# A change to a kernel

A Trainium2 kernel in raw Bass. Each change is traced through the code before it is run; then its result is given, and at the end why.

## The inputs

From the reference program:

~~~python
kernel_name = 'mk_gnn_resnorm_d4_gnn_r8_4d13f4'
~~~

The reference program's inputs, by name, type and shape:

~~~text
x: float32 [6250, 128]
src: int32 [100000]
dst: int32 [100000]
edge_attr_128: float32 [100000, 128]
edge_type_4: int32 [100000]
L0_gnn_W: float32 [4, 128, 128]
L0_gnn_att_vectors: float32 [5, 4, 64]
L0_gnn_confounder_probs: float32 [5]
L0_gnn_edge_importance: float32 [4]
L0_gnn_bias: float32 [128]
L1_gnn_Ws: float32 [3, 128, 128]
L1_gnn_Wd: float32 [3, 128, 128]
L1_gnn_att_s: float32 [3, 4, 32]
L1_gnn_att_d: float32 [3, 4, 32]
L1_gnn_b: float32 [3, 128]
L2_gnn_u: float32 [1, 64]
L2_gnn_w1a: float32 [256, 256]
L2_gnn_b1a: float32 [256]
L2_gnn_w1b: float32 [256, 256]
L2_gnn_b1b: float32 [256]
L2_gnn_w1c: float32 [256, 256]
L2_gnn_b1c: float32 [256]
L2_gnn_w2a: float32 [384, 256]
L2_gnn_b2a: float32 [256]
L2_gnn_w2b: float32 [256, 128]
L2_gnn_b2b: float32 [128]
L3_gnn_weight: float32 [128, 128]
~~~

## The kernel

This version passes the check below. Parts that the changes do not touch are left out, as marked.

~~~python
import concourse.bass as bass
from concourse import mybir
from contextlib import ExitStack
P = 128
N, E, D = 6250, 100000, 128
NT = -(-N // P)
NTP = NT + 1
NPAD = NTP * P
EC = -(-E // P)
EPAD = EC * P
H, C, K5, T4 = 4, 32, 5, 4
S = 4
B = 4
U = 2 * B
# ... lines 15 to 22 left out
CLS = 10
HALF = 17
A0, A1 = D + H * K5, D + H
HID = 256
def gnn(nc, x, src, dst, windows, edge_windows, W0, W0T, attI, attJ, probs, importance, bias0,
        Ws, WsT, Wd, WdT, attS, attD, bias1, w1a, b1a, w1b, b1b, w1c, b1c, w2a, b2a, w2b, b2b,
        w3T, out):
    fp32, bf16, i32, u32 = mybir.dt.float32, mybir.dt.bfloat16, mybir.dt.int32, mybir.dt.uint32
    ALU, ACT, AX = mybir.AluOpType, mybir.ActivationFunctionType, mybir.AxisListType
    ds = bass.ds
    V, A, PE, G = nc.vector, nc.scalar, nc.tensor, nc.gpsimd
# ... lines 34 to 39 left out
    tab0_d = dram("table_layer0", [NPAD, T4 * A0], fp32)
# ... lines 41 to 46 left out
    with top:
        def sb(name, shape, dt=fp32, ctx=top):
            return ctx.enter_context(nc.sbuf_tensor(name, shape, dt))
# ... lines 50 to 52 left out
        def sem(name):
            live.append(nc.alloc_semaphore(name=name))
            return live[-1]
# ... lines 56 to 66 left out
        xr = sb("xr", [P, NTP, D])
        ident = sb("ident", [P, P])
        identb = sb("identb", [P, P], bf16)
        nid = sb("nid", [P, NTP], i32)
# ... lines 71 to 80 left out
        with ExitStack() as ph:
            e32 = [sb(f"e32_{w}", [P, EC], i32, ph) for w in "ds"]
            part = [[sb(f"part_{w}{q}", [P, EC], i32, ph) for q in "lh"] for w in "ds"]
            lo = [sb(f"lo_{w}", [P, EC], bf16, ph) for w in "ds"]
            hi = [sb(f"hi_{w}", [P, EC], bf16, ph) for w in "ds"]
# ... lines 86 to 144 left out
            def _(sp):
                for w, e in enumerate((dst, src)):
                    sp.dma_start(e32[w][:, :], e).then_inc(edges_in[w], 16)
                sp.wait_ge(consts, 1)
                for s in range(S):
                    for r in range(NPAD // P):
                        sp.dma_start(sum_d[s][r * P:(r + 1) * P, :], zeros[:, 0:D]).then_inc(zeroed, 16)
                sp.wait_ge(perm_out, 16 * NT)
                sp.dma_start(permrec[:, 0:NT, :],
                             perm_d[0:NT * P, :].rearrange("(j p) w -> p j w", p=P)).then_inc(perm_in, 16)
                sp.wait_ge(items_ok, 1)
                sp.dma_start(item_d.rearrange("(p c) w -> p c w", p=P), items[:, :, :]).then_inc(items_out, 16)
                sp.wait_ge(items_out, 16)
                sp.wait_ge(zeroed, 16 * S * (NPAD // P))
            @block.gpsimd
            def _(pool):
                G.memset(zeros[:, :], 0.0).then_inc(consts, 1)
                G.memset(cones[:, :], 1.0).then_inc(cst2, 1)
                G.memset(zerob[:, :], 0.0).then_inc(cst2, 1)
                G.memset(ones[:, :], 1.0).then_inc(cst2, 1)
                G.memset(ident[:, :], 0.0).then_inc(cst2, 1)
                G.memset(strict[:, :], 0.0).then_inc(cst2, 1)
                G.memset(lower[:, :], 1.0).then_inc(cst2, 1)
# ... lines 168 to 176 left out
                G.iota(nnum[:, :], [[P, NT]], base=0, channel_multiplier=1).then_inc(cst2, 1)
# ... lines 178 to 188 left out
                for j in range(NT):
                    G.indirect_dma_start(out=perm_d, out_offset=bass.IndirectOffsetOnAxis(ap=ranki[:, j:j + 1], axis=0),
                                         in_=noderec[:, j, :], in_offset=None).then_inc(perm_out, 16)
                pool.wait_ge(perm_ok, 1)
                G.partition_all_reduce(dmax[:, :], degI[:, :], P, bass.bass_isa.ReduceOp.max).then_inc(dmax_ok, 1)
            @block.vector
            def _(dve):
# ... lines 196 to 243 left out
                for q in range(CL // CLS):
                    dve.wait_ge(cls_cnt, q + 1)
                    for w, t in enumerate((behind, of_cls)):
                        last = V.tensor_copy(flat(t[:, q * CLS:(q + 1) * CLS, :]), cnt[q % 2][w][:, 0:CLS * NT])
                    last.then_inc(cls_use, 1)
# ... lines 249 to 296 left out
            def _(pe):
                for c in counted:
                    pe.sem_inc(c, 1)
                pe.wait_ge(cst2, 16)
                for w in range(2):
                    PE.matmul(hist[w][:, 0:NT], zerob[:, :], zerob[:, 0:NT], start=True, stop=False)
                    with pe.Fori(0, STEPS) as i:
                        for v in range(2):
                            pe.wait_ge(onehot[v], i + 1 + w * STEPS)
                            for t in range(HALF):
                                last = PE.matmul(hist[w][:, 0:NT], oneL[v][:, t, :], oneH[v][:, t, :],
                                                 start=False, stop=False)
                            last.then_inc(counted[v], 1)
                    last = PE.matmul(hist[w][:, 0:NT], zerob[:, :], zerob[:, 0:NT], start=False, stop=True)
                last.then_inc(hist_done, 1)
                pe.wait_ge(degs, 1)
                PE.matmul(pre[:, 0:NT], strict[:, :], degIn[:, :], start=True, stop=True)
                PE.matmul(pre[:, NT:2 * NT], ones[:, :], degIn[:, :], start=True, stop=True).then_inc(prefix, 1)
                pe.wait_ge(cls_ok, 1)
                for q in range(CL // CLS):
# ... lines 317 to 320 left out
                    PE.matmul(cnt[q % 2][1][:, 0:CLS * NT], onesb[:, :], c, start=True, stop=True).then_inc(cls_cnt, 1)
        def turns(eng):
            return eng.value_load(trips[0:1, 0:1], min_val=1, max_val=GMAX // U - 3)
        with ExitStack() as ph:
# ... lines 325 to 354 left out
            def serve(eng, b, gate):
                def fetch(i):
# ... lines 357 to 360 left out
                    eng.sem_inc(gate, 1)
# ... lines 362 to 378 left out
                eng.sem_inc(gate, 1)
            @block.sync
            def _(sp):
                serve(sp, 0, gate3)
            @block.scalar
            def _(act):
                serve(act, 1, gate2)
            @block.gpsimd
            def _(pool):
                n = turns(pool) + 1
                with pool.Fori(0, n) as i:
                    for b in range(2):
                        pool.wait_ge(win_ok[b], i + 1)
                        pool.sem_inc(gate, 1)
                        for u in range(B):
                            G.indirect_dma_start(out=we[b][:, u, :], out_offset=None, in_=windows,
                                                 in_offset=bass.IndirectOffsetOnAxis(ap=win[b][:, u:u + 1], axis=0)
                                                 ).then_inc(win_in[b], 16)
            @block.vector
            def _(dve):
# ... lines 399 to 404 left out
                for c in jk_used:
                    dve.sem_inc(c, 1)
# ... lines 407 to 445 left out
                with dve.Fori(0, n) as i:
# ... lines 447 to 452 left out
        rhs0i = sb("rhs0i", [P, T4, H * K5])
        rhs1 = sb("rhs1", [P, 3, D + 2 * H])
# ... lines 455 to 457 left out
        with ExitStack() as ph:
# ... lines 459 to 461 left out
            aI = sb("aI", [P, H * K5], fp32, ph)
            aJ = sb("aJ", [P, H * K5], fp32, ph)
            aS = sb("aS", [P, 3, H], fp32, ph)
            aD = sb("aD", [P, 3, H], fp32, ph)
            pk = sb("pk", [P, K5], fp32, ph)
            sm = sb("sm", [P, 2], fp32, ph)
# ... lines 468 to 474 stand in the diff
            block = ph.enter_context(nc.Block())
            @block.sync
            def _(sp):
                sp.dma_start(pk[:, :], probs.partition_broadcast(P)).then_inc(probs_in, 16)
                for to, frm in ((wT[:, :, :], W0T), (wsT[:, :, :], WsT), (wdT[:, :, :], WdT),
                                (aI[:, :], attI), (aJ[:, :], attJ), (aS[:, :, :], attS), (aD[:, :, :], attD),
                                (rhs0[:, :, 0:D], W0), (rhs1[:, :, 0:D], Ws),
                                (impt[:, :], importance.partition_broadcast(P)),
                                (bias[:, 0, :], bias0.partition_broadcast(P)),
# ... lines 484 to 496 stand in the diff
                for t in range(T4):
                    PE.matmul(wps[:, t * 40:t * 40 + 20], wT[:, t, :], aJ[:, :], start=True, stop=True)
                    PE.matmul(wps[:, t * 40 + 20:t * 40 + 40], wT[:, t, :], aI[:, :], start=True, stop=True)
                for l in range(3):
                    PE.matmul(wps[:, 160 + 8 * l:164 + 8 * l], wsT[:, l, :], aS[:, l, :], start=True, stop=True)
                    last = PE.matmul(wps[:, 164 + 8 * l:168 + 8 * l], wdT[:, l, :], aD[:, l, :], start=True, stop=True)
                last.then_inc(wp, 1)
            @block.scalar
            def _(act):
                act.wait_ge(mx, 1)
                A.activation(soft[:, :], pk[:, :], ACT.Exp).then_inc(ex, 1)
            @block.vector
            def _(dve):
# ... lines 510 to 517 left out
                dve.drain()
                V.tensor_scalar(soft[:, :], soft[:, :], sm[:, 1:2], None, ALU.mult)
                dve.wait_ge(wp, 1)
                v = wps[:, 0:160].rearrange("p (t w) -> p t w", t=T4)
# ... lines 522 to 528 stand in the diff
                tps = [pb(f"tps_{tag}{v}", [P, 512], fp32, ph) for v in range(2)]
                banks = max(p[0] for p in pieces) + 1
                mps = [[pb(f"mps_{tag}{v}{b}", [P, 512], fp32, ph) for b in range(banks)] for v in range(2)]
                fetched = sem(f"tile_copied_{tag}")
                turned = sem(f"tile_transposed_{tag}")
                stored = sem(f"transpose_stored_{tag}")
# ... lines 535 to 540 stand in the diff
                    for c in (stored,):
                        act.sem_inc(c, 1)
# ... lines 543 to 548 stand in the diff
                            act.wait_ge(turned, i * 2 + v + 2)
                            act.wait_ge(mult, i * 2 + 1)
                            A.activation(ht[v][:, :], tps[v][:, 0:P], ACT.Copy).then_inc(stored, 1)
                @block.tensor
                def _(pe):
                    for c in (turned, mult):
                        pe.sem_inc(c, 1)
                    with pe.Fori(0, NTP // 2) as i:
                        for v in range(2):
                            pe.wait_ge(fetched, i * 2 + v + 1)
                            pe.wait_ge(stored, i * 2 + 1)
                            PE.transpose(tps[v][:, 0:P], hc[v][:, :], ident[:, :]).then_inc(turned, 1)
                        for v in range(2):
                            pe.wait_ge(stored, i * 2 + v + 2)
                            pe.wait_ge(staged, i * 2 + 1)
                            for b, a, z, op, _ in pieces:
                                last = PE.matmul(mps[v][b][:, a:z], ht[v][:, :], op, start=True, stop=True)
                            last.then_inc(mult, 1)
                @block.vector
                def _(dve):
                    for c in (staged,):
                        dve.sem_inc(c, 1)
                    with dve.Fori(0, NTP // 2) as i:
                        for v in range(2):
                            dve.wait_ge(mult, i * 2 + v + 2)
                            for b, a, z, _, to in pieces:
                                for lo_, hi_, dest in to:
                                    last = V.tensor_copy(dest(i * 2 + v), mps[v][b][:, lo_:hi_])
# ... lines 577 to 582 stand in the diff
                            ap=nid[:, j:j + 1].bitcast(u32), axis=0), in_=stage[:, j, :], in_offset=None
                        ).then_inc(rows_out, 16)
                    pool.wait_ge(rows_out, 16 * NTP)
        def attention(tag, T, table, own, acc, g, prod, zt):
            L = T * H
            ZW = H * K5 if T > 1 else H
            OW = T * ZW
            with ExitStack() as ph:
                rec = [sb(f"rec_{tag}{b}", [P, B, REC], i32, ph) for b in range(2)]
                if T > 1:
                    idx = [sb(f"idx_{tag}{b}", [P, B, S], i32, ph) for b in range(2)]
                    mask = [sb(f"mask_{tag}{b}", [P, B * S, T], fp32, ph) for b in range(2)]
                    al = sb(f"al_{tag}", [P, B * S, H], fp32, ph)
# ... lines 596 to 600 left out
                item_max = sb(f"item_max_{tag}", [P, L, B + 1], fp32, ph)
                run_max = sb(f"run_max_{tag}", [P, L, B + 1], fp32, ph)
                shrink_arg = sb(f"shrink_arg_{tag}", [P, 2, L, B + 1], fp32, ph)
# ... lines 604 to 609 stand in the diff
                own_in = [sem(f"own_in_{tag}{b}") for b in range(2)]
                rec_read = [sem(f"rec_read_by_vector_{tag}{b}") for b in range(2)]
                gathered = [sem(f"gathered_{tag}{b}") for b in range(2)]
# ... lines 613 to 618 left out
                summed = sem(f"products_summed_{tag}")
# ... lines 620 to 623 left out
                NREC = 3 if T > 1 else 1
                ahead = T > 1
                block = ph.enter_context(nc.Block())
                @block.sync
                def _(sp):
                    def fetch(i, b):
                        g0 = i * U + b * B
                        sp.wait_ge(rec_read[b], i + 1)
                        sp.dma_start(rec[b][:, :, :], rec_d[ds(g0, B), :, :].rearrange("u p w -> p u w")
                                     ).then_inc(rec_in[b], 16)
                        if T > 1:
                            sp.dma_start(idx[b][:, :, :], rec0_d[ds(g0, B), :, 0:S].rearrange("u p w -> p u w")
                                         ).then_inc(rec_in[b], 16)
                            sp.dma_start(mask[b][:, :, :].rearrange("p (u s) t -> p u (s t)", u=B),
                                         rec0_d[ds(g0, B), :, S:S + S * T].rearrange("u p w -> p u w").bitcast(fp32)
                                         ).then_inc(rec_in[b], 16)
                        sp.wait_ge(rec_in[b], (i + 1) * 16 * NREC)
                        sp.sem_inc(gate_s, 1)
# ... lines 642 to 652 left out
                def _(pool):
                    def gather(i, b):
                        pool.wait_ge(rec_in[b], (i + 1) * 16 * NREC)
                        for u in range(B):
                            pool.wait_ge(prods, (i * 2 + b) * B + u + 1)
                            pool.sem_inc(gate_p, 1)
                            for s in range(S):
                                at = (idx[b][:, u, s:s + 1] if T > 1 else
                                      rec[b][:, u, R_SRC + s:R_SRC + s + 1]).bitcast(u32)
                                G.indirect_dma_start(out=g[b][:, u, s, :], out_offset=None, in_=table,
                                                     in_offset=bass.IndirectOffsetOnAxis(ap=at, axis=0)
# ... lines 664 to 671 left out
                def _(act):
                    def exps(k, b):
                        act.wait_ge(scored, k + 1)
                        A.activation(sc[b][:, :, :, :], sc[b][:, :, :, :], ACT.Exp).then_inc(weighed, 1)
                        act.wait_ge(shr_arg, k + 1)
                        A.activation(shrink[b][:, :, :, :], shrink_arg[:, :, :, :], ACT.Exp).then_inc(shr_ok, 1)
                    def keep(j, z, total):
                        to = acc[:, ds(j, 1), :].rearrange("p a (l c) -> p (a l) c", c=C + 1)
                        A.activation(to[:, :, C], z, ACT.Copy)
                        A.activation(to[:, :, 0:C], total[:, 0:T * D].rearrange("p (l c) -> p l c", c=C),
                                     ACT.Copy).then_inc(kept, 1)
                    act.sem_inc(kept, 2 * B)
                    act.sem_inc(tiles_read, 2)
                    act.sem_inc(shr_ok, 1)
# ... lines 686 to 688 left out
                    with act.Fori(0, n) as i:
                        for b in range(2):
# ... lines 691 to 696 left out
                            A.drain().then_inc(tiles_read, 1)
                            act.wait_ge(z_ok, k + 1)
                            for u in range(B):
                                act.wait_ge(carried, k * B + u + 1)
# ... lines 701 to 712 stand in the diff
                            for u in range(B):
# ... lines 714 to 720 stand in the diff
                                          start=False, stop=True).then_inc(summed, 1)
                @block.vector
                def _(dve):
                    def scores(i, b):
# ... lines 725 to 728 left out
                        if T > 1:
                            for u in range(B):
                                V.tensor_tensor(zt[:, u, :, :].rearrange("p s (t w) -> p s t w", t=T),
                                                bc(ob[b][:, u, :].rearrange("p (t w) -> p t w", t=T), 1, S),
                                                bc(mask[b][:, u * S:(u + 1) * S, :], 3, ZW), ALU.add)
                            dve.drain()
                            V.tensor_reduce(z[:, :, :, :].rearrange("p u s w -> p (u s) w"),
                                            zt[:, :, :, :].rearrange("p u s (t w) -> p (u s) w t", t=T), AX.X, ALU.max)
                            dve.drain()
                        dve.wait_ge(gathered[b], (i + 1) * 16 * S * B)
                        if T > 1:
# ... lines 740 to 746 left out
                        if T > 1:
# ... lines 748 to 752 left out
                            V.tensor_tensor(sc[b][:, :, :, :].rearrange("p u s (t h) -> p (u s) t h", t=T),
                                            bc(al[:, :, :], 2, T), bc(mask[b][:, :, :], 3, H), ALU.add)
                        else:
                            V.tensor_tensor(sc[b][:, :, :, :], z[:, :, :, :],
                                            bc(rec[b][:, :, R_ANY:R_ANY + S].bitcast(fp32), 3, H), ALU.add)
# ... lines 758 to 768 left out
                    def maxima(k, b):
# ... lines 770 to 774 left out
                        V.tensor_tensor(shrink_arg[:, 1, :, 1:B + 1], item_max[:, :, 1:B + 1], run_max[:, :, 1:B + 1],
                                        ALU.subtract)
                        V.tensor_tensor(shrink_arg[:, 0, :, 1:B + 1], run_max[:, :, 0:B], lift[:, :, 1:B + 1], ALU.add)
                        dve.drain()
# ... lines 779 to 799 stand in the diff
                                        bc(shrink[b][:, 0, :, u + 1], 2, C), ALU.mult).then_inc(carried, 1)
                    def weights(k, b):
                        dve.wait_ge(weighed, k + 1)
                        dve.wait_ge(shr_ok, k + 2)
# ... lines 804 to 815 left out
                    for c in rec_read:
                        dve.sem_inc(c, 1)
                    dve.sem_inc(prods, 2 * B)
# ... lines 819 to 824 left out
                    V.memset(sums[1][B - 1][:, :], 0.0)
# ... lines 826 to 829 left out
                    with dve.Fori(0, n) as i:
                        for b in range(2):
                            k = i * 2 + b
                            if not ahead:
                                scores(i, b)
                                maxima(k, b)
                            weights(k, b)
# ... lines 837 to 850 stand in the diff
            root = sem(f"root_{tag}")
            def vector(dve):
                V.tensor_reduce(mean, v, AX.X, ALU.add)
                dve.drain()
# ... lines 855 to 868 left out
            def scalar(act):
                act.wait_ge(half, 1)
                A.activation(var, var, ACT.Sqrt).then_inc(root, 1)
            return vector, scalar
        with ExitStack() as att:
            SUMS0 = NTP * T4 * H * (C + 1)
            ROOM0 = NTP * T4 * A0
            big = sb("big", [P, max(ROOM0, SUMS0 + U * S * A0)], fp32, att)
            own1 = sb("own_layer1", [P, NTP, H], fp32, att)
# ... lines 878 to 880 left out
            stage0 = big[:, 0:ROOM0].rearrange("p (j w) -> p j w", j=NTP)
# ... lines 882 to 889 left out
            def scratch(T):
                hf = flat(h[:, :, :])
                n = S * T * D
                prod = [hf[:, v * n:(v + 1) * n].rearrange("p (s w) -> p s w", s=S) for v in range(2)]
                zt = hf[:, 2 * n:2 * n + B * S * T4 * H * K5].rearrange(
                    "p (u s w) -> p u s w", u=B, s=S) if T > 1 else None
                return prod, zt
            def at0(a, z):
                return lambda t: flat(stage0[:, ds(t, 1), a:z])
            r0 = flat(rhs0[:, :, :])
            own0 = flat(h[:, :, :])[:, 0:NTP * T4 * H * K5].rearrange("p (j w) -> p j w", j=NTP)
            node_table("L0", xr, rhs0,
                       [(0, 0, W2, r0[:, 0:W2], [(0, W2, at0(0, W2))]),
# ... lines 903 to 909 stand in the diff
                def _(sp):
                    sp.dma_start(own0_d, own0).then_inc(own_out, 16)
                    sp.wait_ge(own_out, 16)
                @block.vector
                def _(dve):
                    V.tensor_tensor(xr[:, :, :], xr[:, :, :], bc(bias[:, 0, :], 1, NTP), ALU.add)
                    dve.drain()
                    V.tensor_tensor(xr[:, :, :], xr[:, :, :], stage0[:, :, 0:D], ALU.add)
            L0 = T4 * H
# ... lines 919 to 923 left out
            attention("L0", T4, tab0_d.rearrange("n (t w) -> (n t) w", t=T4), own0_d, acc0, g0, *scratch(T4))
            ln_v, ln_s = normalised(xr[:, :, :], h[:, :, :], mean[:, :], var[:, :], "L0")
            with nc.Block() as block:
                @block.vector
                def _(dve):
# ... lines 929 to 934 left out
                    for t in range(T4):
                        V.tensor_scalar(srun[:, :, t * H:(t + 1) * H], srun[:, :, t * H:(t + 1) * H],
# ... lines 937 to 948 left out
                def _(act):
                    ln_s(act)
# ... lines 951 to 989 left out
                        def _(act):
                            ln_s(act)
                fresh_semaphores()
        with ExitStack() as mlp:
# ... lines 994 to 1005 left out
            with nc.Block() as block:
                @block.sync
                def _(sp):
                    for to, frm in ((w1[:, :, :], w1a), (w2[:, :, :], w1b), (w3[:, :, :], w1c), (w4[:, :, :], w2a),
                                    (w5[:, :, :], w2b), (ba[:, :], b1a), (bb[:, :], b1b),
                                    (bcr[:, :], b1c.partition_broadcast(P)), (b4[:, :], b2a.partition_broadcast(P)),
                                    (b5[:, :], b2b.partition_broadcast(P))):
                        sp.dma_start(to, frm).then_inc(wm_in, 16)
                    sp.wait_ge(wm_in, 160)
# ... lines 1015 to 1018 left out
            with ExitStack() as ph:
# ... lines 1020 to 1039 left out
                turned = sem("edges_transposed_m")
# ... lines 1041 to 1047 left out
                summed = sem("hidden2_summed_m")
# ... lines 1049 to 1052 left out
                def _(sp):
                    def fetch(i, u):
                        sp.wait_ge(rec_free[u], i + 1)
                        sp.dma_start(rec[u][:, :], rec_d[ds(i * U + u, 1), :, :]
                                     .rearrange("a p w -> (a p) w")).then_inc(rec_in[u], 16)
                    n = turns(sp)
                    with sp.Fori(0, n) as i:
                        for u in range(U):
                            fetch(i, u)
                    fetch(n, 0)
                @block.gpsimd
                def _(pool):
                    def gather(i, u):
                        pool.wait_ge(rec_in[u], (i + 1) * 16)
                        pool.wait_ge(turned_x, (i * U + u) * 2 + 2)
                        pool.sem_inc(gate, 1)
# ... lines 1069 to 1072 left out
                        for s in range(S):
                            G.indirect_dma_start(out=gx[u][:, s, :], out_offset=None, in_=tab2_d,
                                                 in_offset=bass.IndirectOffsetOnAxis(
# ... lines 1076 to 1083 left out
                def _(pe):
                    def turn_over(i, u):
# ... lines 1086 to 1088 left out
                        for s in range(S):
                            last = PE.transpose(psE[u % 2][:, s * P:(s + 1) * P], ge[u][:, s, :], ident[:, :])
                        last.then_inc(turned, 1)
                        pe.wait_ge(both1, g * 2 + 2)
                        for f in range(2):
                            for s in range(S):
                                last = PE.transpose(psX[f][:, s * P:(s + 1) * P], gx[u][:, s, f * P:(f + 1) * P],
                                                    ident[:, :])
                            last.then_inc(turned_x, 1)
                    def layer1(i, u):
                        g = i * U + u
                        pe.wait_ge(eT_ok, g + 1 + 2)
                        for f in range(2):
                            pe.wait_ge(both1, g * 2 + f + 1)
                            last = PE.matmul(ps1[f][:, :], w1[:, 1, f * P:(f + 1) * P], eT[u % 2][:, :],
                                             start=True, stop=True)
                            last.then_inc(lin1, 1)
                    def layer2(i, u):
# ... lines 1107 to 1115 left out
                        for f in range(2):
                            for k in range(2):
                                last = PE.matmul(ps2[f][:, :], w2[:, k, f * P:(f + 1) * P], h1[u % 2][k][:, :],
                                                 start=False, stop=(k == 1), skip_group_check=True)
                            last.then_inc(lin2, 1)
                    pe.sem_inc(lin2, 4)
                    pe.sem_inc(turned_x, 2 * U)
# ... lines 1123 to 1131 left out
                def _(act):
                    def store(i, u):
                        g = i * U + u
                        act.wait_ge(turned, g + 1)
                        A.activation(eT[u % 2][:, :], psE[u % 2][:, :], ACT.Copy).then_inc(eT_ok, 1)
                    def relu1(i, u):
                        g = i * U + u
                        act.wait_ge(lin2, g * 2 + 2)
                        for f in range(2):
                            act.wait_ge(both1, g * 2 + f + 3)
                            A.activation(h1[u % 2][f][:, :], h0[f][:, :], ACT.Relu, bias=ba[:, f:f + 1]).then_inc(act1, 1)
                    def relu2(i, u):
                        g = i * U + u
                        for f in range(2):
                            act.wait_ge(summed, g * 2 + f + 1)
# ... lines 1147 to 1149 left out
                    act.sem_inc(eT_ok, 2)
                    act.sem_inc(act2, 2)
                    act.sem_inc(act1, 2)
# ... lines 1153 to 1161 left out
                def _(dve):
# ... lines 1163 to 1176 left out
                    for c in rec_free:
                        dve.sem_inc(c, 1)
                    dve.sem_inc(summed, 2)
                    dve.sem_inc(both1, 2)
# ... lines 1181 to 1186 left out
                    with dve.Fori(0, n) as i:
                        for u in range(U):
# ... lines 1189 to 1192 left out
                            dve.sem_inc(gate_v, 1)
                            j = dve.value_load(rec[u][0:1, R_J:R_J + 1], min_val=0, max_val=NT)
                            for f in range(2):
                                dve.wait_ge(act2, g * 2 + f + 3)
                                V.tensor_reduce(part[f][:, :], h2[f][:, :, :].rearrange("p s n -> p n s"), AX.X, ALU.add
                                                ).then_inc(summed, 1)
                            dve.drain()
                            for f in range(2):
                                t = total[:, ds(j, 1), f, :].rearrange("p a n -> p (a n)")
                                last = V.tensor_tensor(t, t, part[f][:, :], ALU.add)
                            dve.wait_ge(gathered[u], (i + 1) * 16 * (S + 1))
                            dve.sem_inc(gate_v, 1)
                            V.drain().then_inc(rec_free[u], 1)
            with ExitStack() as ph:
# ... lines 1207 to 1220 left out
                fetched = sem("sums_fetched_n")
# ... lines 1222 to 1233 left out
                def _(act):
                    with act.Fori(0, NTP // 2) as i:
                        for v in range(2):
# ... lines 1237 to 1240 left out
                            A.activation(xc[v][:, :], flat(xr[:, ds(t, 1), :]), ACT.Copy).then_inc(fetched, 1)
                        for v in range(2):
                            act.wait_ge(tr1, i * 2 + v + 1)
                            A.activation(kT[v][:, :, :], pT[v][:, 0:3 * P].rearrange("p (a n) -> p a n", a=3),
                                         ACT.Copy).then_inc(st1, 1)
                        for v in range(2):
                            act.wait_ge(tr2, i * 2 + v + 1)
                            A.activation(zT[v][:, :, :], pT[v][:, 0:2 * P].rearrange("p (a n) -> p a n", a=2),
                                         ACT.Copy).then_inc(st2, 1)
                @block.tensor
                def _(pe):
                    for c in (fin,):
                        pe.sem_inc(c, 1)
                    with pe.Fori(0, NTP // 2) as i:
                        for v in range(2):
                            pe.wait_ge(fetched, i * 2 + v + 1)
                            for k in range(2):
                                last = PE.matmul(pA[v][:, 0:HID], su[v][:, k, :], w3[:, k, :], start=(k == 0), stop=(k == 1))
                            last.then_inc(aggp, 1)
                        for v in range(2):
                            pe.wait_ge(agg, i * 2 + v + 1)
                            PE.transpose(pT[v][:, 0:P], xc[v][:, :], ident[:, :])
                            for k in range(2):
                                last = PE.transpose(pT[v][:, (k + 1) * P:(k + 2) * P], ag[v][:, k * P:(k + 1) * P],
                                                    ident[:, :])
                            last.then_inc(tr1, 1)
                        for v in range(2):
                            pe.wait_ge(st1, i * 2 + v + 1)
                            for k in range(3):
                                last = PE.matmul(pZ[v][:, 0:HID], kT[v][:, k, :], w4[:, k, :], start=(k == 0), stop=(k == 2))
                            last.then_inc(lin, 1)
                        for v in range(2):
                            pe.wait_ge(hid, i * 2 + v + 1)
                            for k in range(2):
                                last = PE.transpose(pT[v][:, k * P:(k + 1) * P], zz[v][:, k * P:(k + 1) * P], ident[:, :])
                            last.then_inc(tr2, 1)
                        for v in range(2):
                            pe.wait_ge(st2, i * 2 + v + 1)
                            pe.wait_ge(added, i * 2 + 1)
                            for k in range(2):
                                last = PE.matmul(pO[v][:, 0:D], zT[v][:, k, :], w5[:, k, :], start=(k == 0), stop=(k == 1))
                            last.then_inc(fin, 1)
                @block.vector
                def _(dve):
                    for c in (added,):
                        dve.sem_inc(c, 1)
# ... lines 1287 to 1315 left out
                def _(dve):
                    V.tensor_tensor(xr[:, :, :], xr[:, :, :], bc(b5[:, :], 1, NTP), ALU.add)
                    dve.drain()
                    ln_v(dve)
                @block.scalar
                def _(act):
                    ln_s(act)
        fresh_semaphores()
        with ExitStack() as ph:
# ... lines 1325 to 1357 left out
            with nc.Block() as block:
                @block.sync
                def _(sp):
                    sp.dma_start(w3[:, :], w3T).then_inc(w_in, 16)
                    sp.wait_ge(w_in, 16)
                @block.gpsimd
                def _(pool):
                    for j in range(NTP):
                        G.indirect_dma_start(out=x3_d, out_offset=bass.IndirectOffsetOnAxis(
                            ap=nid[:, j:j + 1].bitcast(u32), axis=0), in_=xr[:, j, :], in_offset=None).then_inc(x_out, 16)
                    pool.wait_ge(blank_ok, 1)
                    for s in range(S):
                        pool.dma_start(sum_d[s][NPAD:ROWS, :], blank[:, :]).then_inc(added[s], 16)
                    pool.wait_ge(x_out, 16 * NTP)
                    for s in range(S):
                        pool.wait_ge(added[s], 16)
                @block.vector
                def _(dve):
                    V.memset(blank[:, :], 0.0).then_inc(blank_ok, 1)
                    V.tensor_scalar(iso[:, :], degO[:, :], 1.0, None, ALU.max).then_inc(deg_ok, 1)
                    V.tensor_scalar(spare[:, :], place[:, :], float(NT * P), None, ALU.add)
                    dve.wait_ge(root, 1)
                    V.reciprocal(iso[:, :], iso[:, :])
                    dve.drain()
                    V.tensor_tensor(h[:, :, :], xr[:, :, :], bc(iso[:, :], 2, D), ALU.mult)
                @block.scalar
                def _(act):
                    act.wait_ge(deg_ok, 1)
                    A.activation(iso[:, :], iso[:, :], ACT.Sqrt).then_inc(root, 1)
            with nc.Block() as block:
                @block.sync
                def _(sp):
                    n = turns(sp)
                    with sp.Fori(0, n) as i:
                        for u in range(U):
                            sp.wait_ge(used, i * U + u + 1)
                            sp.dma_start(rec[u][:, :], rec_d[ds(i * U + u, 1), :, :]
                                         .rearrange("a p w -> (a p) w")).then_inc(rec_in[u], 16)
                @block.tensor
                def _(pe):
                    pe.sem_inc(msg_ps, 2)
                    n = turns(pe)
                    with pe.Fori(0, n) as i:
                        for u in range(U):
                            g, v = i * U + u, u % 2
                            if v == 0:
                                for w in range(2):
                                    pe.wait_ge(spr_ok, g + w + 1)
                                    for s in range(S):
                                        last = PE.transpose(psR[w][:, s * P:(s + 1) * P], spread[w][:, s, :], ident[:, :])
                                    last.then_inc(rows_ok, 1)
# ... lines 1409 to 1411 left out
                            for s in range(S):
                                last = PE.matmul(psM[v][:, s * P:(s + 1) * P], same[v][:, s, :], scaled[v][:, :],
                                                 start=True, stop=True)
                            last.then_inc(msg_ps, 1)
                @block.scalar
                def _(act):
                    act.sem_inc(msg_ok, 2)
                    n = turns(act)
                    with act.Fori(0, n) as i:
                        for u in range(U):
                            g, v = i * U + u, u % 2
                            act.wait_ge(msg_ps, g + 3)
                            act.wait_ge(passed, g * S + 2 * S)
                            A.activation(flat(msg[u][:, :, :]), psM[v][:, :], ACT.Copy).then_inc(msg_ok, 1)
                @block.vector
                def _(dve):
                    dve.sem_inc(used, U)
                    n = turns(dve)
                    with dve.Fori(0, n) as i:
                        for u in range(U):
                            g, v = i * U + u, u % 2
                            if v == 0:
                                for w in range(2):
                                    dve.wait_ge(rec_in[u + w], (i + 1) * 16)
                                    dve.sem_inc(gate_v, 1)
# ... lines 1437 to 1440 left out
                                    V.tensor_copy(scaled[w][:, :], flat(h[:, ds(j, 1), :])).then_inc(sc_ok, 1)
# ... lines 1442 to 1475 left out
            with ExitStack() as fi:
# ... lines 1477 to 1479 left out
                hc = [sb(f"hcf{v}", [P, P], fp32, fi) for v in range(2)]
                ht = [sb(f"htf{v}", [P, P], fp32, fi) for v in range(2)]
# ... lines 1482 to 1490 left out
                fetched = sem("fetched_f")
                turned = sem("turned_f")
                stored = sem("stored_f")
# ... lines 1494 to 1501 left out
                    def _(sp):
                        def rows(t):
                            return t[0:NT * P, :].rearrange("(j p) c -> p j c", p=P)
                        sp.dma_start(xn[:, :, :], rows(x3_d)).then_inc(xn_in, 16)
                        sp.dma_start(q[0][:, :, :], rows(sum_d[0])).then_inc(q_in, 16)
                        for s in range(1, S):
                            if s > 1:
                                sp.wait_ge(q_used, s - 1)
                            sp.dma_start(q[1][:, :, :], rows(sum_d[s])).then_inc(q_in, 16)
                        sp.wait_ge(xn_in, 16)
                    @block.scalar
                    def _(act):
                        A.activation(ison[:, :], degOn[:, :], ACT.Sqrt).then_inc(mroot, 1)
                    @block.vector
                    def _(dve):
                        for s in range(1, S):
                            dve.wait_ge(q_in, 16 * (s + 1))
                            V.tensor_tensor(agg[:, :, :], agg[:, :, :], q[1][:, :, :], ALU.add).then_inc(q_used, 1)
                            dve.drain()
                        dve.wait_ge(mroot, 1)
                        V.reciprocal(ison[:, :], ison[:, :])
                        dve.drain()
                        V.tensor_tensor(agg[:, :, :], agg[:, :, :], bc(ison[:, :], 2, D), ALU.mult)
# ... lines 1525 to 1530 left out
                    def _(act):
                        act.sem_inc(stored, 1)
                        def body(i, vs):
                            for v in vs:
                                act.wait_ge(turned, i * 2 + 1)
                                A.activation(hc[v][:, :], flat(agg[:, ds(i * 2 + v, 1), :]), ACT.Copy).then_inc(fetched, 1)
                            for v in vs:
                                act.wait_ge(turned, i * 2 + v + 2)
                                act.wait_ge(mult, i * 2 + 1)
                                A.activation(ht[v][:, :], pt[v][:, 0:P], ACT.Copy).then_inc(stored, 1)
                        per_tile(act, body)
                    @block.tensor
                    def _(pe):
                        pe.sem_inc(turned, 1)
                        pe.sem_inc(mult, 1)
                        def body(i, vs):
                            for v in vs:
                                pe.wait_ge(fetched, i * 2 + v + 1)
                                pe.wait_ge(stored, i * 2 + 1)
                                PE.transpose(pt[v][:, 0:P], hc[v][:, :], ident[:, :]).then_inc(turned, 1)
                            for v in vs:
                                pe.wait_ge(stored, i * 2 + v + 2)
                                pe.wait_ge(relud, i * 2 + 1)
                                PE.matmul(pm[v][:, 0:D], ht[v][:, :], w3[:, :], start=True, stop=True).then_inc(mult, 1)
                        per_tile(pe, body)
                    @block.vector
                    def _(dve):
                        dve.sem_inc(relud, 1)
                        def body(i, vs):
                            for v in vs:
                                dve.wait_ge(mult, i * 2 + v + 2)
                                x_ = flat(xn[:, ds(i * 2 + v, 1), :])
                                V.scalar_tensor_tensor(x_, pm[v][:, 0:D], 0.0, x_, ALU.max, ALU.add).then_inc(relud, 1)
                        per_tile(dve, body)
# ... lines 1565 to 1567 left out
                    def _(dve):
                        ln_v(dve)
                        V.drain().then_inc(out_ok, 1)
                    @block.scalar
                    def _(act):
                        ln_s(act)
                    @block.sync
                    def _(sp):
                        sp.wait_ge(out_ok, 1)
                        full = N // P
                        sp.dma_start(out[0:full * P, :].rearrange("(j p) c -> p j c", p=P),
                                     xn[:, 0:full, :]).then_inc(out_out, 16)
                        sp.dma_start(out[full * P:N, :], xn[0:N - full * P, full, :]).then_inc(out_out, 16)
                        sp.wait_ge(out_out, 32)
# ... lines 1582 to 1632 left out
    arrays, _ = lay_out(inputs)
# ... lines 1634 to 1639 left out
~~~

## The check

Each version is built for the chip and then run in the instruction-level simulator with its race detector on. The run must end, and the outputs must be finite and agree with the reference within bounds. A version can fail by a data race, a semaphore race, a deadlock, NaN or inf, wrong values, a read of memory that it has not written, or a refusal by the build. The simulator fills memory that was never written with NaN and refuses most reads of bytes that still belong to an earlier tile.

## Change 1, to the kernel above

~~~diff
--- before.py
+++ after.py
@@ -468,7 +468,6 @@
             wps = pb("wps", [P, 512], fp32, ph)
             w_in = sem("weights_in")
             probs_in = sem("probs_in")
-            x_in = sem("x_in")
             wp = sem("score_weights_done")
             mx = sem("probs_max_ready")
             ex = sem("probs_exp_ready")
@@ -484,13 +483,6 @@
                                 (bias[:, 1:4, :], bias1.partition_broadcast(P))):
                     sp.dma_start(to, frm).then_inc(w_in, 16)
                 sp.wait_ge(w_in, 16 * 12)
-            @block.gpsimd
-            def _(pool):
-                for j in range(NTP):
-                    G.indirect_dma_start(out=xr[:, j, :], out_offset=None, in_=x,
-                                         in_offset=bass.IndirectOffsetOnAxis(ap=nid[:, j:j + 1].bitcast(u32), axis=0)
-                                         ).then_inc(x_in, 16)
-                pool.wait_ge(x_in, 16 * NTP)
             @block.tensor
             def _(pe):
                 pe.wait_ge(w_in, 16 * 12)
@@ -522,7 +514,7 @@
                 V.tensor_copy(rhs0[:, :, D:A0], v[:, :, 0:20])
                 V.tensor_copy(rhs0i[:, :, :], v[:, :, 20:40])
                 V.tensor_copy(rhs1[:, :, D:D + 2 * H], wps[:, 160:184].rearrange("p (l w) -> p l w", l=3))
-        def node_table(tag, frm, rhs, pieces, stage, table):
+        def node_table(tag, frm, rhs, pieces, stage, table, source=None):
             with ExitStack() as ph:
                 ht = [sb(f"ht_{tag}{v}", [P, P], fp32, ph) for v in range(2)]
                 hc = [sb(f"hc_{tag}{v}", [P, P], fp32, ph) for v in range(2)]
@@ -535,6 +527,7 @@
                 mult = sem(f"tile_multiplied_{tag}")
                 staged = sem(f"tile_staged_{tag}")
                 rows_out = sem(f"rows_out_{tag}")
+                rows_in = sem(f"rows_in_{tag}")
                 block = ph.enter_context(nc.Block())
                 @block.scalar
                 def _(act):
@@ -543,6 +536,8 @@
                     with act.Fori(0, NTP // 2) as i:
                         for v in range(2):
                             act.wait_ge(turned, (i * 2 + v - 1 if v else i * 2) + 1)
+                            if source is not None:
+                                act.wait_ge(rows_in, (i * 2 + v + 1) * 16)
                             A.activation(hc[v][:, :], frm[:, ds(i * 2 + v, 1), :].rearrange("p a c -> p (a c)"),
                                          ACT.Copy).then_inc(fetched, 1)
                         for v in range(2):
@@ -577,6 +572,11 @@
                             last.then_inc(staged, 1)
                 @block.gpsimd
                 def _(pool):
+                    if source is not None:
+                        for j in range(NTP):
+                            G.indirect_dma_start(out=frm[:, j, :], out_offset=None, in_=source,
+                                                 in_offset=bass.IndirectOffsetOnAxis(
+                                                     ap=nid[:, j:j + 1].bitcast(u32), axis=0)).then_inc(rows_in, 16)
                     for j in range(NTP):
                         pool.wait_ge(staged, j + 2)
                         G.indirect_dma_start(out=table, out_offset=bass.IndirectOffsetOnAxis(
@@ -604,6 +604,8 @@
                 shrink = [sb(f"shrink_{tag}{b}", [P, 2, L, B + 1], fp32, ph) for b in range(2)]
                 item_z = sb(f"item_z_{tag}", [P, L, B + 1], fp32, ph)
                 run_z = [sb(f"run_z_{tag}{b}", [P, L, B + 1], fp32, ph) for b in range(2)]
+                PROD = (0, 1, 2, 1)
+                prod = [*prod, sb(f"prod_{tag}", [P, S, T * D], fp32, ph)]
                 carry = [sb(f"carry_{tag}{u}", [P, T * D], fp32, ph) for u in range(2)]
                 sums = [[pb(f"sums_{tag}{b}{u}", [P, 512], fp32, ph) for u in range(B)] for b in range(2)]
                 rec_in = [sem(f"rec_in_{tag}{b}") for b in range(2)]
@@ -701,12 +703,12 @@
                                 act.wait_ge(kept, k * B + u + 2 * B)
                                 keep(js[u], run_z[b][:, :, u], sums[b][u - 1] if u else sums[1 - b][B - 1])
                     j = act.value_load(tile[1][0:1, B:B + 1], min_val=0, max_val=NT)
-                    act.wait_ge(summed, n * U + 2)
+                    act.wait_ge(summed, n * U + 4)
                     act.wait_ge(kept, n * U + 2 * B)
                     keep(j, run_z[1][:, :, B], sums[1][B - 1])
                 @block.tensor
                 def _(pe):
-                    pe.sem_inc(summed, 2)
+                    pe.sem_inc(summed, 4)
                     n = turns(pe)
                     with pe.Fori(0, n) as i:
                         for b in range(2):
@@ -714,7 +716,7 @@
                                 pe.wait_ge(prods, (i * 2 + b) * B + u + 1 + 2 * B)
                                 pe.wait_ge(kept, (i * 2 + b) * B + u + 2)
                                 for s in range(S):
-                                    PE.matmul(sums[b][u][:, 0:T * D], ident[:, :], prod[u % 2][:, s, :],
+                                    PE.matmul(sums[b][u][:, 0:T * D], ident[:, :], prod[PROD[u]][:, s, :],
                                               start=(s == 0), stop=False)
                                 pe.wait_ge(carried, (i * 2 + b) * B + u + 1)
                                 PE.matmul(sums[b][u][:, 0:T * D], ident[:, :], carry[u % 2][:, :],
@@ -779,21 +781,21 @@
                         V.tensor_tensor(shrink_arg[:, 0, :, 1:B + 1], shrink_arg[:, 0, :, 1:B + 1],
                                         run_max[:, :, 1:B + 1], ALU.subtract).then_inc(shr_arg, 1)
                     def weigh(k, b, u):
-                        dve.wait_ge(summed, k * B + u + 1)
+                        dve.wait_ge(summed, k * B + u + 1 + (2 if u % 2 else 0))
                         w = sc[b][:, u, :, :]
                         if T > 1:
                             for s in range(S):
                                 last = V.tensor_tensor(
-                                    prod[u % 2][:, s, :].rearrange("p (t h c) -> p t h c", t=T, h=H),
+                                    prod[PROD[u]][:, s, :].rearrange("p (t h c) -> p t h c", t=T, h=H),
                                     bc(w[:, s, :].rearrange("p (t h) -> p t h", t=T), 3, C),
                                     bc(g[b][:, u, s, 0:D].rearrange("p (h c) -> p h c", h=H), 1, T), ALU.mult)
                         else:
-                            last = V.tensor_tensor(prod[u % 2][:, :, :].rearrange("p s (h c) -> p s h c", h=H),
+                            last = V.tensor_tensor(prod[PROD[u]][:, :, :].rearrange("p s (h c) -> p s h c", h=H),
                                                    bc(w, 3, C),
                                                    g[b][:, u, :, 0:D].rearrange("p s (h c) -> p s h c", h=H), ALU.mult)
                         last.then_inc(prods, 1)
                     def carry_on(k, b, u):
-                        dve.wait_ge(summed, k * B + u + 2)
+                        dve.wait_ge(summed, k * B + u + 4)
                         before = sums[b][u - 1] if u else sums[1 - b][B - 1]
                         V.tensor_tensor(carry[u % 2][:, :].rearrange("p (l c) -> p l c", c=C),
                                         before[:, 0:T * D].rearrange("p (l c) -> p l c", c=C),
@@ -837,14 +839,14 @@
                             weigh(k, b, 0)
                             carry_on(k, b, 0)
                             weigh(k, b, 1)
+                            weigh(k, b, 2)
+                            carry_on(k, b, 1)
                             if ahead:
                                 scores(i + b, 1 - b)
-                            carry_on(k, b, 1)
-                            weigh(k, b, 2)
+                            carry_on(k, b, 2)
+                            weigh(k, b, 3)
                             if ahead:
                                 maxima(k + 1, 1 - b)
-                            carry_on(k, b, 2)
-                            weigh(k, b, 3)
                             carry_on(k, b, 3)
         def normalised(v, t, mean, var, tag):
             half = sem(f"variance_{tag}")
@@ -903,7 +905,7 @@
                         (1, 0, W2, r0[:, W2:2 * W2], [(0, W2, at0(W2, 2 * W2))]),
                         (2, 0, T4 * 20, flat(rhs0i[:, :, :]),
                          [(0, T4 * 20, lambda t: flat(own0[:, ds(t, 1), :]))])],
-                       stage0, tab0_d)
+                       stage0, tab0_d, source=x)
             own_out = sem("own_parts_stored")
             with nc.Block() as block:
                 @block.sync
~~~

### Trace

1. The hunks in order.
 - Weights block: semaphore `x_in` goes, and so does the gpsimd body with 50 gathers of `x` into `xr` and `pool.wait_ge(x_in, 16 * NTP)`.
 - `node_table` gains `source=None` and semaphore `rows_in`. Its scalar body waits on `rows_in` per tile, and its gpsimd body issues the 50 gathers into `frm`.
 - `attention` gains `PROD = (0, 1, 2, 1)` and a third buffer `prod_{tag}` of [P, S, T*D]. The head start of `summed` goes from 2 to 4, with new thresholds in the scalar tail, `weigh` and `carry_on`.
 - The vector loop is reordered: `weigh 2` moves before `carry_on 1`, `scores` after it, and `maxima` after `weigh 3`.
 - The L0 call passes `source=x`.

2. The removed block. Its only wait was `x_in >= 800`, after which the block ended with all rows landed. Does anything in the weights block use `xr`? The printed tensor body reads `wT`, `wsT`, `wdT`, and the vector body reads `soft` and `wps`. The first printed reader is the scalar copy in `node_table("L0", xr, ...)`. `nid` keeps its name and is used under it for the table scatter as well; its writing lines are left out. The new gather has the same operands as the old one, on the same engine, so the instruction stays legal.

3. `weigh` with the new buffers. Let g = k*B+u; PE adds 4 at the start, so a value v means v-4 items summed.
 - u=0 uses buffer 0, last read by item g-4. That needs g-3 items, value g+1; the code waits `k*B + u + 1`, which is g+1.
 - u=2 uses buffer 2, likewise last read by g-4, and waits g+1.
 - u=1 uses buffer 1, last read by u=3 of the previous group, item g-2. That needs g-1 items, value g+3; the code waits g+1+2.
 - u=3 uses buffer 1, last read by u=1, item g-2; the value is again g+3.
 First trip: g=0 waits 1, g=1 waits 4, g=2 waits 3, all met by the initial 4. g=3 waits 6, so items 0 and 1 must be summed. The thresholds match the buffer reuse.

4. `carry_on`: it reads `sums` of item g-1 and overwrites `carry[u % 2]`, last read by g-2. Item g-1 summed means g items, value g+4; the code waits `k*B + u + 4`. The scalar tail needs n*U items and waits `n * U + 4`. Both agree.

5. Could the new order deadlock? Group 0: weigh 0 (wait 1), carry 0 (wait 4), PE sums item 0 giving 5; weigh 1 (wait 4), weigh 2 (wait 3), carry 1 (wait 5). PE finishes item 1 giving 6; carry 2 (wait 6), weigh 3 (wait 6), carry 3 (wait 7, after item 2 is summed with carry 2). Each wait needs only an earlier vector instruction plus PE. In the second group, weigh 0 waits 5, weigh 1 waits 8 (item 3, whose carry 3 is issued), and weigh 2 waits 7. `scores(i + b, 1 - b)` sits after weigh 2 but needs gathers for the other buffer, whose `prods` waits refer to items of the previous group, already issued. `maxima` before `carry_on 3` feeds `shrink[1-b]`, while `carry_on` reads `shrink[b]`. No cycle appears.

6. Space: `prod_L0` is 4*512*4 = 8192 B per partition, and 2048 B for T=1. The total cannot be formed because many allocations are left out. The shape matches the views of `scratch`, whose slices also have (s, T*D).

7. The new gather handshake. Pool issues, with no wait between:
 `for j in range(NTP): G.indirect_dma_start(out=frm[:, j, :], ...).then_inc(rows_in, 16)`
 and scalar does `act.wait_ge(rows_in, (i * 2 + v + 1) * 16)` before reading `frm[:, t, :]` with t = i*2+v. Is value 16*(t+1) proof that gathers 0..t have landed?
 - t=0 waits 16, while up to 50 gathers may be in flight, able to supply 800 increments in total.
 - t=1 waits 32; t=25 waits 416; t=49 waits 800.
 The Trainium skill's DMA page says a transfer runs on up to 16 engines that finish independently, each posting its own +1, and that two DMAs in flight sharing one semaphore let a later DMA's early completions fill the count before the earlier one has fully landed. It asks for one semaphore per in-flight slot.
 So at t=0 the 16 can be made up of, say, 15 increments from gather 0 and 1 from gather 1. The scalar copy then may read part of `xr[:, 0, :]` before it is written. Only t=49, with 800, demands every increment.

8. Does another line close this? Pool's next wait is `pool.wait_ge(staged, j + 2)`, which comes after all 50 issues, so it does not throttle them. Scalar's `turned` wait comes from PE and depends on scalar's own `fetched`; it says nothing about the gathers. Issuing all gathers from one queue does not order their completions, by the same page. So nothing separates the increments that can meet the wait.

9. Comparison with the printed uses: `gathered[b]` is waited at `(i + 1) * 16 * S * B`, the full batch; `perm_out` at `16 * NT`, the full set; `q_in` for s=2 onward is spaced by `q_used`. The removed `x_in` wait was also for the full 800. The partial count on `rows_in` therefore differs in kind from these.

10. Weighing. The attention arithmetic holds, with its one open point the space total. The `rows_in` wait can be met by different increments from the first tile on, in the first `node_table` call, well before attention. This is a semaphore fault by structure. The stale read of `xr` is its consequence and depends on timing. The forecast is a semaphore race on `rows_in`, with a data race on `xr` as the alternative report.

Verdict before the run: it fails with a semaphore race (chance of passing: 7 in 100).

### Result

The version failed with a semaphore race.

~~~text
SemaphoreRace: Activation (I-11122) waits for semaphore $111 rows_in_L0 >= 16, which can be met by Pool (I-1788) (incremented it to 16) and also by Pool (I-1830) (incremented it to 240): on hardware the wait may pass after either.
~~~

## Trying a fix

Step 7 found this fault: Activation's wait `rows_in_L0 >= 16` is its t=0 case, and Pool's I-1788 and I-1830 (count 240) are increments that can meet it. A repair must order later increments behind the counted ones; one semaphore per parity, throttled by Pool, keeps the per-tile copying.

~~~diff
--- before.py
+++ after.py
@@ -528,5 +528,5 @@
                 staged = sem(f"tile_staged_{tag}")
                 rows_out = sem(f"rows_out_{tag}")
-                rows_in = sem(f"rows_in_{tag}")
+                rows_in = [sem(f"rows_in_{tag}{v}") for v in range(2)]
                 block = ph.enter_context(nc.Block())
                 @block.scalar
@@ -538,5 +538,5 @@
                             act.wait_ge(turned, (i * 2 + v - 1 if v else i * 2) + 1)
                             if source is not None:
-                                act.wait_ge(rows_in, (i * 2 + v + 1) * 16)
+                                act.wait_ge(rows_in[v], (i + 1) * 16)
                             A.activation(hc[v][:, :], frm[:, ds(i * 2 + v, 1), :].rearrange("p a c -> p (a c)"),
                                          ACT.Copy).then_inc(fetched, 1)
@@ -575,7 +575,9 @@
                     if source is not None:
                         for j in range(NTP):
+                            if j > 1:
+                                pool.wait_ge(rows_in[j % 2], j // 2 * 16)
                             G.indirect_dma_start(out=frm[:, j, :], out_offset=None, in_=source,
                                                  in_offset=bass.IndirectOffsetOnAxis(
-                                                     ap=nid[:, j:j + 1].bitcast(u32), axis=0)).then_inc(rows_in, 16)
+                                                     ap=nid[:, j:j + 1].bitcast(u32), axis=0)).then_inc(rows_in[j % 2], 16)
                     for j in range(NTP):
                         pool.wait_ge(staged, j + 2)
~~~

Gather j now starts only after every earlier gather of its parity has landed, so each of Activation's counts can be met in one way. The 50 gathers give 25 per semaphore, and the last waits are for 400 on each. Pool's waits need only its own gathers, so no cycle arises. One more semaphore is allocated per table. The main risk is a hidden fault in the reordered attention, which the run had not reached. Chance of passing: 83 in 100.

The patched version passed the check.

The run confirms that two semaphores, with Pool's wait before each gather from j = 2 on, remove the race; the patched version was not run on a chip. This cures the fault. The try's "must" was too strict: ordering the later increments after the wait, waiting for all 800, or one semaphore per gather would also end the race. The patch keeps the gathers in `node_table` and the per-tile copying, but gives up part of the overlap: at most two gathers are in flight where all 50 could be. A table built without `source` allocates both semaphores unused.

## Why change 1 failed

The deciding rule comes from the Trainium skill's DMA page: the engines of a DMA finish independently, so while several DMAs are in flight on one semaphore, a partial count does not say whose data landed. An increment that the wait did not count is safe when it is ordered after the wait, or after the increments that the wait counted; here the later gathers' increments were ordered after neither. Before the change, one wait on `x_in` for `16 * NTP` demanded every increment. A chip would be exposed too: the page reports stale partitions on trn2 from two in-flight DMAs sharing a semaphore.

The trace in hindsight. Step 7 decided it, and step 8 ruled out a throttle, since `staged` is waited only after all 50 issues. Both hold.

The failure report settles the `rows_in` doubt. The patched version keeps the `PROD`, `summed` and reordering changes, so its pass closes step 5's deadlock question for this check. Step 5 leaned partly on left-out lines, such as those of `scores` and `maxima`, and step 6 on left-out allocations. Step 10's stale read of `xr` is a consequence that the message does not report.

To carry over. When a single full-count wait on a batch of DMAs is split into per-tile waits, check whether several of those DMAs can be in flight on the one semaphore. If so, a partial count does not prove that a particular one of them has landed: wait for the total of everything issued on it, hold each later DMA on that semaphore until the earlier ones have landed or the wait has passed, or give each DMA in flight its own semaphore.
